# A change to a kernel

A Trainium2 kernel in raw Bass for eight cores. Each change is traced through the code before it is run; then its result is given, and at the end why.

## The inputs

From the reference program:

~~~python
kernel_name = 'mk_xattn_ffn_d2_seqx_r8_77def8'
~~~

The reference program's inputs, by name, type and shape, before any split over the cores:

~~~text
x: float32 [4, 512, 128]
ctx_1024: float32 [4, 32, 128]
mask_BxS2_bk0: bool [4, 32]
L0_xattn_qkv_w: float32 [384, 128]
L0_xattn_qkv_b: float32 [384]
L0_xattn_sa_out_w: float32 [128, 128]
L0_xattn_sa_out_b: float32 [128]
L0_xattn_in_proj_w: float32 [384, 128]
L0_xattn_in_proj_b: float32 [384]
L0_xattn_mha_out_w: float32 [128, 128]
L0_xattn_mha_out_b: float32 [128]
L0_xattn_lin1_w: float32 [512, 128]
L0_xattn_lin1_b: float32 [512]
L0_xattn_lin2_w: float32 [128, 512]
L0_xattn_lin2_b: float32 [128]
L0_xattn_ln1_g: float32 [128]
L0_xattn_ln1_b: float32 [128]
L0_xattn_ln2_g: float32 [128]
L0_xattn_ln2_b: float32 [128]
L0_xattn_ln3_g: float32 [128]
L0_xattn_ln3_b: float32 [128]
L0_ffn_gate_w: float32 [128, 8]
L0_ffn_gate_b: float32 [8]
L0_ffn_w1: float32 [8, 128, 128]
L0_ffn_b1: float32 [8, 128]
L0_ffn_w2: float32 [8, 128, 128]
L0_ffn_b2: float32 [8, 128]
L1_xattn_ln_x_w: float32 [128]
L1_xattn_ln_x_b: float32 [128]
L1_xattn_ln_l_w: float32 [128]
L1_xattn_ln_l_b: float32 [128]
L1_xattn_Wq: float32 [128, 512]
L1_xattn_Wkv: float32 [128, 1024]
L1_xattn_q_scale: float32 [64]
L1_xattn_k_scale: float32 [64]
L1_xattn_Wo: float32 [512, 128]
L1_xattn_ln_o_w: float32 [128]
L1_xattn_ln_o_b: float32 [128]
L1_ffn_gate_weight: float32 [32, 128]
L1_ffn_e_score_correction_bias: float32 [32]
L1_ffn_experts_gate_up: float32 [32, 128, 128]
L1_ffn_experts_down: float32 [32, 128, 64]
L1_ffn_shared_gate_w: float32 [128, 128]
L1_ffn_shared_up_w: float32 [128, 128]
L1_ffn_shared_down_w: float32 [128, 128]
~~~

## The kernel

This version passes the check below. Parts that the changes do not touch are left out, as marked.

~~~python
from contextlib import ExitStack
import concourse.bass as bass
from concourse import mybir
F32, F16, U8 = mybir.dt.float32, mybir.dt.float16, mybir.dt.uint8
ALU = mybir.AluOpType
ACT = mybir.ActivationFunctionType
AX = mybir.AxisListType
P = 128
CORES, B, S, M = 8, 4, 512, 32
HALVES = CORES // B
SH = S // HALVES
NT = SH // P
KT = S // P
H0, D0 = 8, 16
FF = 512
FC = FF // P
E0, K0 = 8, 2
H1, D1 = 8, 64
INNER = H1 * D1
PAIRS = H1 // 2
HG = P // M
GROUPS = H1 // HG
E1, I1 = 32, 64
EP = E1 // 2
PLANES = EP + 1
NG, TG, K1 = 8, 4, 6
GS = E1 // NG
ROUTE_SCALE = 2.5
SIM_SCALE = 8.0
EPS = 1e-5
L2_EPS = 1e-12
SENT = -3.0e38
PICK = 3.0e38
MASKED = 1.0e30
EXP_ROOM = 80.0
WS = 2.0 ** 10
AS = 2.0 ** 6
DS = 1.0 / (WS * AS)
QS = 2.0 ** 8
KS = 2.0 ** 5
PARTS = 2
QUAD = 32
OWN, OTHER, LATE, SETUP = 0, 1, 2, 3
SLAB_I = [("ident", P)]
SLAB_A = [("head_of_row", H0), ("own_group", H1),
# ... lines 46 to 49 left out
SLAB_F = [("lin1T", FF), ("lin2T", FC * P), ("gate_w", E0)]
SLAB_E = [("w1", E0 * P), ("w2", E0 * P)]
SLAB_K = [("Wk", INNER), ("Wv", INNER), ("Wq", INNER)]
PIECE = 512
SLAB_G = [(nm + str(k), PIECE) for k in range(EP * P // PIECE) for nm in ("gateT", "upT")] + [("shared", 2 * P)]
SLAB_D = [("Wo", PAIRS * P), ("route_wT", E1), ("downT", EP * P), ("sh_downT", P)]
SLABS = [SLAB_I, SLAB_A, SLAB_K, SLAB_F, SLAB_E, SLAB_G, SLAB_D]
IN_I, IN_A, IN_K, IN_F, IN_E, IN_G, IN_D = range(len(SLABS))
ROWS = [("sa_b", P), ("mha_b", P), ("lin2_b", P), ("ln3_g", P), ("ln3_b", P), ("lno_w", P), ("lno_b", P),
        ("gate_b", E0), ("route_b", E1), ("q_scale", D1), ("k_scale", D1)]
PIECES = [("w1", IN_E, 0, E0 * P), ("Wk", IN_K, 0, INNER), ("Wv", IN_K, 0, INNER), ("Wq", IN_K, 0, INNER)]
FIRST_G = len(PIECES)
PIECES += [(nm, IN_G, 0, n) for nm, n in SLAB_G]
SPLIT = SLAB_E[:1] + SLAB_K
ITEMS = [("ctx", 0, 0)] + [("own", h, kp) for kp in range(KT // 2) for h in range(H1)]
FIRST_ITEMS = 1 + H1
LAG = 2
OF_GROUP = [[n for n, i in enumerate(ITEMS) if i[0] == "own" and i[1] // HG == g] for g in range(GROUPS)]
GROUP_START, GROUP_END = [z[0] for z in OF_GROUP], [z[-1] for z in OF_GROUP]
DV = D1 + 1
SLOTS = 3
SIM_BANK = [n % 2 if n < FIRST_ITEMS else n % 3 for n in range(len(ITEMS))]
def last_user(slots, n):
    return max((m for m in range(n) if slots[m] == slots[n]), default=None)
FU_SLOTS = 8
EARLY = 7
AHEAD = 4
ROUTE_STEPS = 4
ORDER_TEXT = """
    own.x_stats other.x_stats set.fold_w own.x_norm other.x_norm set.fold_bias own.x_turn set.context_kv other.x_turn
    set.ctx_stats own.fold other.fold own.n1_norm set.query_keys set.ctx_norm set.bias_halves set.consts own.n1_turn
    set.ctx_turn set.value_out own.scores other.n1_norm set.ctx_rows1 set.ctx_unit own.probs other.n1_turn
    other.scores other.probs own.probs_turn set.ctx_scaled own.ca own.n2_norm set.split/1 set.ctx_halves set.split/4
    other.probs_turn other.ca own.n2_turn own.lin1 set.split/5 other.n2_norm set.split/2 own.lin2 set.ctx_turn1
    own.n3_norm other.n2_turn set.b2_parts set.split/0 own.y_norm other.lin1 set.shift set.split/6 own.y_turn
    own.gate0 own.hidden/0 own.hidden/1 other.lin2 own.out/0 own.hidden/2 own.out/1 own.hidden/3 other.n3_norm
    own.out/2 own.hidden/4 own.out/3 other.y_norm own.hidden/5 set.split/7 own.out/4 other.y_turn own.hidden/6
    own.out/5 other.gate0 own.hidden/7 set.split/8 own.out/6 other.hidden/0 own.out/7 other.hidden/1 own.moe_back
    other.out/0 other.hidden/2 set.split/3 other.out/1 other.hidden/3 own.lat_norm other.out/2 own.lat_turn
    other.hidden/4 other.out/3 own.q_rows other.hidden/5 own.k_rows other.out/4 own.k_high/0 other.hidden/6
    own.k_low/0 own.k_high/1 own.q_unit/0 other.out/5 own.q_unit/1 own.k_low/1 other.hidden/7 own.k_turn/0
    own.k_turn/1 own.q_low/0 own.q_low/1 own.k_norm other.out/6 own.q_turn/0 own.q_turn/1 own.v_rows
    other.out/7 other.moe_back late.attn/0 other.lat_norm late.attn/1 other.lat_turn late.attn/2 late.attn/3
    other.k_rows other.k_high/0 other.k_low/0 other.k_high/1 late.attn/4 late.attn/5 other.k_norm other.k_low/1
    other.v_rows late.attn/6 set.split/9 other.k_turn/0 other.k_turn/1 late.attn/7 late.attn/8 late.attn/9
    late.attn/10 late.attn/11 late.attn/12 late.attn/13 late.attn/14 late.attn/15 late.attn/16 late.attn/17
    late.wo_first late.attn/18 set.split/10 set.split/11 late.wo late.no_norm set.split/12 late.z_norm late.z_turn
    late.route late.pick/0 late.gate_up/0 late.pick/1 late.gate_up/1 late.gate_up/2 late.gate_up/3 late.pick/2
    late.pick/3 late.comb1_turn late.gate_up/4 late.down/0 late.gate_up/5 late.down/1 late.gate_up/6 late.down/2
    late.down/3 late.down/4 late.gate_up/7 late.down/5 late.gate_up/8 late.down/6 late.gate_up/9 late.down/7
    late.gate_up/10 late.down/8 late.gate_up/11 late.down/9 late.gate_up/12 late.down/10 late.gate_up/13 late.down/11
    late.gate_up/14 late.down/12 late.gate_up/15 late.down/13 late.gate_up/16 late.down/14 late.down/15 late.down/16
    late.down/17 late.ffn_back
"""
def steps(text):
    out = []
    for word in text.split():
        stream, step = word.split(".")
        name, *k = step.split("/")
        k = tuple(int(z) for z in k)
        of = {"own": OWN, "other": OTHER, "late": LATE, "set": SETUP}[stream]
        out.append((of, (name, *k) if k or of == SETUP else name))
    return out
ORDER = steps(ORDER_TEXT)
SPLIT_ORDER = [step[1] for stream, step in ORDER if stream == SETUP and step[0] == "split"]
def width(cols):
    return sum(n for _, n in cols)
def offsets(cols):
    at, out = 0, {}
    for name, n in cols:
        out[name] = (at, n)
        at += n
    return out
def named(step):
    return step if isinstance(step, tuple) else (step, 0)
def two_layer_kernel(nc, x, ctx_in, ctxT_in, mask, slabs_in, rows, b2_in, sel0_in, sel1_in, out):
    with ExitStack() as stack:
        def sb(name, shape, dt=F32):
            return stack.enter_context(nc.sbuf_tensor("s_" + name, shape, dt))
        def sem(name):
            return stack.enter_context(nc.semaphore(name))
        def per_half(name):
            return [sem(f"{name}_{s}") for s in ("own", "other")]
        def per_stream(name):
            return [sem(f"{name}_{s}") for s in ("own", "other", "late")]
        X0 = sb("X0", [P, 2, SH])
        xb = sb("xb", [P, 2, SH])
        X = sb("X", [P, 3, SH])
# ... lines 138 to 169 left out
        scor, sfc, comb1 = (sb(n, [P, NT, E1]) for n in ("scor", "sfc", "comb1"))
        grp, hitg = (sb(n, [P, NT, NG + 8]) for n in ("grp", "hitg"))
        cand, hit1 = (sb(n, [P, NT, E1 + 8]) for n in ("cand", "hit1"))
        mx1, topg, top1 = (sb(n, [P, NT, 8]) for n in ("mx1", "topg", "top1"))
        csum = sb("csum", [P, NT])
        part1 = sb("part1", [P, NT, PARTS, E1], F16)
        comb1T = sb("comb1T", [PARTS * E1, SH], F16)
        fg = er[:, 0]
        fu_copy = sb("fu_copy", [P, 2, SH])
        fa = pr[:, :, :].rearrange("p s (j t) -> p (s j) t", j=2)
        Y = sb("Y", [P, SH])
        warm = sb("warm", [1, 1])
        gbuf = sb("gbuf", [P, PIECE + width(SLAB_G)])
        slab = [gbuf[:, PIECE:] if s is SLAB_G else sb("slab%d" % k, [P, width(s)])[:, :] for k, s in enumerate(SLABS)]
        RW = sb("RW", [P, width(ROWS)])
        halves = sb("halves", [P, 2, width(SPLIT)], F16)
        where = {name: slab[k][:, at:at + n] for k, s in enumerate(SLABS) for name, (at, n) in offsets(s).items()}
        row = {name: RW[:, at:at + n] for name, (at, n) in offsets(ROWS).items()}
        split_at = offsets(SPLIT)
        def W(name, k=None, n=P):
            return where[name] if k is None else where[name][:, k * n:(k + 1) * n]
        def W16(name, part, k=0, n=P):
            at = split_at[name][0] + k * n
            return halves[:, part, at:at + n]
        def piece16(piece, part):
            nm, _, c0, cols = PIECES[piece]
            if piece < FIRST_G:
                return halves[:, part, split_at[nm][0] + c0:split_at[nm][0] + c0 + cols]
            at = 2 * PIECE * (piece - FIRST_G) + part * cols
            return gbuf[:, :].bitcast(F16)[:, at:at + cols]
        def plane16(which, p, part):
            if p == EP:
                return piece16(len(PIECES) - 1, part)[:, which * P:(which + 1) * P]
            per = PIECE // P
            return piece16(FIRST_G + 2 * (p // per) + which, part)[:, p % per * P:(p % per + 1) * P]
        ident = W("ident")
        id16 = sb("id16", [P, P], F16)
        b2 = sb("b2", [PARTS * E0, P])
        b2p, b2_low = sb("b2p", [PARTS * E0, P], F16), sb("b2_low", [PARTS * E0, P], F16)
        sel0 = sb("sel0", [PARTS * E0, E0 * P], F16)
        sel1 = sb("sel1", [PARTS * E1, EP * P], F16)
        maskb = sb("maskb", [P, 1], U8)
        mhalf = sb("mhalf", [P, H1])
        lnl_as = sb("lnl_as", [P, 2])
        ones = sb("ones", [2 * QUAD, P], F16)
        bias_rows = sb("bias_rows", [2 * QUAD, 2 * P + H0 * M], F16)
        FOLD_B, LIN2_B, QUERY_B = bias_rows[:, 0:P], bias_rows[:, P:2 * P], bias_rows[:, 2 * P:]
        foldT = sb("foldT", [P, P])
        fold_row = sb("fold_row", [1, P])
        ctx_rows, ctxT = sb("ctx_rows", [M, P]), sb("ctxT", [P, M])
        cstat, cmv, cve, crstd = (sb(n, [M, w]) for n, w in (("cstat", 6), ("cmv", 2), ("cve", 1), ("crstd", 1)))
        ctx_nrm, ctx_nT = sb("ctx_nrm", [M, P]), sb("ctx_nT", [P, HG, M])
        kT0, vT0 = sb("kT0", [P, M]), sb("vT0", [P, M])
        Kb, Vb = sb("Kb", [P, H0 * M]), sb("Vb", [P, H0 * M])
        QK = sb("QK", [P, H0 * M])
# ... lines 225 to 234 left out
        shift, mb = sb("shift", [P, 1]), sb("mb", [P, 1])
        PS = stack.enter_context(nc.psum_tensor("PS", [P, 8, 512], F32))
        TR, RS, SA, SB_ = 0, 1, 2, 3
        def bank(hf, which):
            return PS[:, 4 * hf + which, :]
        TURNED_K = [(RS, TR), (SA, SB_)]
        PROBS = [SB_, SA]
        HIDDEN = [SA, SB_, TR, RS]
        EXPERT, EXPERT_OUT = [SA, TR], [RS, SB_]
        SIM = [bank(0, SA), bank(0, SB_), bank(1, SA)]
        PV = [[bank(g, RS), bank(g, TR)] for g in range(GROUPS)]
        OUT_TURN = bank(1, SB_)
        GATE_PS, UP_PS = [bank(0, SA), bank(0, SB_)], [bank(0, RS), bank(1, TR)]
        WEIGHT_PS, FFN_PS = [bank(1, SA), bank(1, SB_)], bank(1, RS)
        def both(src, k):
            return src[:, (k % 2) * SH:(k % 2 + 1) * SH]
        def one(src):
            return src[:, 0:SH]
        x_loaded = per_half("x_loaded")
        ctx_in_sb, small_in, rows_in = sem("ctx_in_sb"), sem("small_in"), sem("rows_in")
# ... lines 255 to 258 left out
        ctx_stats, ctx_rstd, ctx_nrm_ready, ctxT_psum, ctx_feat, kv0_psum, kvb_ready = (sem(n) for n in (
            "ctx_stats", "ctx_rstd", "ctx_nrm_ready", "ctxT_psum", "ctx_feat", "kv0_psum", "kvb_ready"))
# ... lines 261 to 265 left out
        FOLD_W, FOLD_ROW = 1, 2
# ... lines 267 to 275 left out
        SCORES, TURNED = 1, 2
        CENTRED, PROBS_READY = 1, 2
        EXPED, PT0_READY, PT1_READY = 1, 2, 3
        GATE, WEIGHTS = 1, 2
        lin1_psum, hid_act, hid_dve = per_half("lin1_psum"), per_half("hid_act"), per_half("hid_dve")
        gate_psum = per_stream("gate_psum")
        comb_ready, combT_ready = sem("comb_ready"), sem("combT_ready")
# ... lines 283 to 287 left out
        q_psum, sqq_ready, ssq_ready, rnq_ready, q_used, q_high, q_low, qT_psum, qT_ready, qB_ready = (
            sem(n) for n in (
            "q_psum", "sqq_ready", "ssq_ready", "rnq_ready", "q_used", "q_high", "q_low", "qT_psum", "qT_ready",
                             "qB_ready"))
        sim_psum, exp_done, pv_done, group_psum, arow_ready, aT_psum, aT_ready, sig_ready = (sem(n) for n in (
            "sim_psum", "exp_done", "pv_done", "group_psum", "arow_ready", "aT_psum", "aT_ready", "sig_ready"))
        lno_ready, b2_split = sem("lno_ready"), sem("b2_split")
        g_psum, u_psum, w1_psum, silu_ready, u_copied, early_gated, u_gated, act_ready, ffn_psum, y_ready = (
            sem(n) for n in ("g_psum", "u_psum", "w1_psum", "silu_ready", "u_copied", "early_gated", "u_gated",
                             "act_ready", "ffn_psum", "y_ready"))
        qb_ready, lin2_b_ready, zeroed = sem("qb_ready"), sem("lin2_b_ready"), sem("zeroed")
        qks_ready, kcf_ready, kc_high = sem("qks_ready"), sem("kcf_ready"), sem("kc_high")
        def gated_plane(p):
            return (early_gated, p + 1) if p < EARLY else (u_gated, p - EARLY + 1)
        def up_free(p):
            return (u_copied, p + 1) if p < EARLY else (u_gated, p - EARLY + 1)
        block = stack.enter_context(nc.Block())
        def tile(t):
            return slice(t * P, (t + 1) * P)
        @block.sync
        def _(sp):
            def rows_of(dram):
                return dram.rearrange("(p t) f -> p (t f)", p=P)
            sp.dma_start(X0[:, OWN, :], rows_of(x[OWN])).then_inc(x_loaded[OWN], 16)
            sp.dma_start(slab[IN_A], slabs_in[IN_A]).then_inc(slab_in[IN_A], 16)
            sp.dma_start(X0[:, OTHER, :], rows_of(x[OTHER])).then_inc(x_loaded[OTHER], 16)
            sp.dma_start(RW[:, :], rows[0, :].partition_broadcast(P)).then_inc(rows_in, 16)
            for k in (IN_K, IN_F, IN_E):
                sp.dma_start(slab[k], slabs_in[k]).then_inc(slab_in[k], 16)
            sp.dma_start(sel0[:, :], sel0_in).then_inc(small_in, 16)
            sp.dma_start(b2[:, :], b2_in).then_inc(small_in, 16)
            sp.dma_start(maskb[:, :], mask).then_inc(small_in, 16)
            sp.dma_start(slab[IN_G], slabs_in[IN_G]).then_inc(slab_in[IN_G], 16)
            sp.dma_start(sel1[:, :], sel1_in).then_inc(small_in, 16)
            sp.dma_start(slab[IN_D], slabs_in[IN_D]).then_inc(slab_in[IN_D], 16)
            sp.wait_ge(b2_split, 1)
            sp.dma_start(b2p[E0:PARTS * E0, :], b2_low[E0:PARTS * E0, :]).then_inc(b2_ready, 16)
            sp.wait_ge(y_ready, 1)
            sp.dma_start(rows_of(out), Y[:, :]).then_inc(stored, 16)
            sp.wait_ge(stored, 16)
        SMALL_IN = 64
        @block.tensor
        def _(pe):
            mm = nc.tensor.matmul
            def turn(dst, src):
                for t in range(NT):
                    last = nc.tensor.transpose(dst[:, tile(t)], src[:, tile(t)], ident)
                return last
            def turn16(dst, src):
                to = dst.bitcast(F16).rearrange("p (h k) -> p h k", k=P)
                for h in range(H1):
                    last = nc.tensor.transpose(to[:, h, :], src[:, h, :], id16[:, :])
                return last
            def mm3(dst, stat_parts, mov_parts):
                mm(dst, stat_parts[0], mov_parts[0], start=True, stop=False)
                mm(dst, stat_parts[0], mov_parts[1], start=False, stop=False)
                return mm(dst, stat_parts[1], mov_parts[0], start=False, stop=True)
            def set_up(name):
                if name == "fold_w":
                    pe.wait_ge(slab_in[IN_A], 16)
                    mm(bank(1, RS)[:, 0:P], W("sa_wv"), W("sa_oT"), start=True, stop=True).then_inc(fold_psum, 1)
                elif name == "fold_bias":
                    pe.wait_ge(slab_in[IN_A], 16)
                    mm(bank(1, SB_)[0:1, 0:P], W("sa_bv"), W("sa_oT"), start=True, stop=True).then_inc(fold_psum, 1)
                elif name == "context_kv":
                    pe.wait_ge(slab_in[IN_A], 16)
                    pe.wait_ge(ctx_in_sb, 32)
                    mm(bank(1, SA)[:, 0:M], W("wkT"), ctxT[:, :], start=True, stop=True)
                    mm(bank(1, SA)[:, M:2 * M], W("wvT"), ctxT[:, :], start=True, stop=True).then_inc(kv0_psum, 1)
                elif name == "ctx_turn":
                    pe.wait_ge(slab_in[IN_I], 16)
                    pe.wait_ge(ctx_nrm_ready, 1)
                    nc.tensor.transpose(bank(0, SB_)[:, 0:M], ctx_nrm[:, :], ident[0:M, 0:M]).then_inc(ctxT_psum, 1)
                elif name == "query_keys":
                    pe.wait_ge(kvb_ready, KEYS0)
                    mm(bank(0, SA)[:, 0:H0 * M], W("wq"), Kb[:, :], start=True, stop=True)
                    mm(bank(1, SA)[0:1, 0:H0 * M], W("bq"), Kb[:, :], start=True, stop=True).then_inc(qkv_psum, 1)
                elif name == "value_out":
                    pe.wait_ge(kvb_ready, VALUES0)
                    pe.wait_ge(fold_row_ready, 1)
                    for g in range(2):
                        last = mm(bank(1, SB_)[:, tile(g)], Vb[:, tile(g)], W("mha_oT"), start=True, stop=True)
                    last.then_inc(qkv_psum, 1)
                elif name == "ctx_rows1":
                    pe.wait_ge(slab_in[IN_K], 16)
                    pe.wait_ge(ctx_feat, 1)
                    src = ctx_nT[:, :, :].rearrange("p j m -> p (j m)")
                    pe.wait_ge(qk_ready, 2)
                    mm(bank(1, SA), src, W("Wk"), start=True, stop=True).then_inc(ctx1_psum, 1)
                    pe.wait_ge(vp_ready, 1)
                    mm(bank(1, SB_), src, W("Wv"), start=True, stop=True).then_inc(ctx1_psum, 1)
                elif name == "ctx_turn1":
                    pe.wait_ge(id_ready, 1)
                    pe.wait_ge(kc16_ready, 1)
                    pe.wait_ge(attn0_act[OTHER], PT1_READY)
                    turn16(bank(1, SA), kc16).then_inc(ctx1_psum, 1)
            def half(h, step):
                name, k = named(step)
                def to_feat(n):
                    pe.wait_ge(nrm_ready[h], n)
                    turn(bank(h, TR), nrm[:, h, :]).then_inc(nrmT_psum[h], 1)
                def rows_product(src, weights, ready, bias=None):
                    for t in range(NT):
                        for j, (s, w) in enumerate(zip(src, weights)):
                            if t == 0:
                                for r, value in ready.get(j, []):
                                    pe.wait_ge(r, value)
                            last = mm(bank(h, RS)[:, tile(t)], s[:, tile(t)], w, start=(j == 0),
                                      stop=(bias is None and j == len(src) - 1))
                        if bias is not None:
                            last = mm(bank(h, RS)[:, tile(t)], ones[:, :], bias, start=False, stop=True)
                    return last
# ... lines 400 to 465 left out
                elif name == "out":
                    if k == 0:
                        pe.wait_ge(b2_ready, 16)
                        pe.wait_ge(small_in, SMALL_IN)
                    if k == 1:
                        pe.wait_ge(gate_read[h], 1)
                    if k >= 2:
                        pe.wait_ge(summed[h], NT * (k - 1))
                    dst = bank(h, EXPERT_OUT[k % 2])
                    mm(one(dst).rearrange("p (t c) -> p t c", t=NT), sel0[:, tile(k)],
                       b2p[:, :].unsqueeze(1).broadcast_to([PARTS * E0, NT, P]), start=True, stop=False)
                    pe.wait_ge(relu_ready[h], k + 1)
                    for t in range(NT):
                        last = mm(dst[:, tile(t)], er[:, h, k % 2, tile(t)], W("w2", k), start=False, stop=(t == NT - 1))
                    last.then_inc(down_done[h], 1)
                elif name == "lat_turn":
                    to_feat(5)
# ... lines 483 to 499 left out
                elif name == "q_turn":
                    pe.wait_ge(q_low, k + 1)
                    pe.wait_ge(kA_ready[h], k + 1)
                    turn16(bank(h, (RS, TR)[k]), q16[:, k]).then_inc(qT_psum, 1)
            def values(n):
                kind, h, kp = ITEMS[n]
# ... lines 506 to 520 left out
            def turn_group(g):
                pe.wait_ge(arow_ready, g + 1)
                if g > 0:
                    pe.wait_ge(aT_ready, g)
                for q in range(PAIRS // GROUPS):
                    for t in range(NT):
                        at = (g * PAIRS // GROUPS + q) * P
                        last = nc.tensor.transpose(both(OUT_TURN, q)[:, tile(t)], arow[:, t, at:at + P], ident)
                last.then_inc(aT_psum, 1)
            def output_product(g):
                pe.wait_ge(aT_ready, g + 1)
                n = PAIRS // GROUPS
                for t in range(NT):
                    for q in range(g * n, (g + 1) * n):
                        last = mm(bank(0, TR)[:, tile(t)], aT[:, q, tile(t)], W("Wo", q), start=(t + q == 0),
                                  stop=(t == NT - 1 and q == PAIRS - 1))
                return last
            def late(step):
# ... lines 539 to 606 left out
                elif name == "down":
                    if k < EP:
                        if k == 0:
                            pe.wait_ge(combT_ready, 1)
                        if k >= 2:
                            pe.wait_ge(act_ready, k - 1)
# ... lines 613 to 618 left out
                            last = mm(FFN_PS[:, tile(t)], fa[:, p % 3, tile(t)],
                                      W("downT", p) if p < EP else W("sh_downT"),
                                      start=(p + t == 0), stop=(p == PLANES - 1 and t == NT - 1))
                        last.then_inc(ffn_psum, 1)
            for stream, step in ORDER:
                if stream == SETUP:
                    set_up(step[0])
                elif stream == LATE:
                    late(step)
                else:
                    half(stream, step)
        @block.scalar
        def _(act):
            def copy(dst, src, scale=1.0):
                return nc.scalar.activation(dst, src, ACT.Copy, scale=scale)
            def affine(dst, src, scale, bias):
                return nc.scalar.activation(dst, src, ACT.Identity, bias=bias, scale=scale)
            def set_up(name, piece=None):
                if name == "ctx_turn":
                    act.wait_ge(slab_in[IN_A], 16)
                    act.wait_ge(ctxT_psum, 1)
                    src = bank(0, SB_)[:, 0:M].unsqueeze(1).broadcast_to([P, HG, M])
                    affine(ctx_nT[:, :, :], src, W("lnx_w"), W("lnx_b")).then_inc(ctx_feat, 1)
                elif name == "query_keys":
                    act.wait_ge(qkv_psum, KEYS0)
                    copy(QK[:, :], bank(0, SA)[:, 0:H0 * M]).then_inc(qk_ready, 1)
                    copy(qb_row[:, :], bank(1, SA)[0:1, 0:H0 * M]).then_inc(qk_ready, 1)
                elif name == "ctx_rows1":
                    act.wait_ge(ctx1_psum, KEYS1)
                    nc.scalar.activation(sqc, bank(1, SA), ACT.Square).then_inc(kc_copied, 1)
                    copy(kcf, bank(1, SA)).then_inc(kc_copied, 1)
                elif name == "ctx_scaled":
                    act.wait_ge(kcf_ready, 1)
                    copy(kc16[:, :, 0:D1], kcf.rearrange("p (h d) -> p h d", d=D1)).then_inc(kc_high, 1)
                elif name == "split":
                    nm, s, c0, cols = PIECES[piece]
                    act.wait_ge(slab_in[s], 16)
                    if piece > FIRST_G:
                        act.wait_ge(low_done_g, piece - FIRST_G)
                    copy(piece16(piece, 0), W(nm)[:, c0:c0 + cols], WS).then_inc(high_done, 1)
# ... lines 659 to 723 left out
            def out_turned(g):
                act.wait_ge(aT_psum, g + 1)
                n = PAIRS // GROUPS
                copy(aT[:, g * n:(g + 1) * n, :].rearrange("p q s -> p (q s)"), OUT_TURN).then_inc(aT_ready, 1)
            def late(step):
                name, k = named(step)
                if name == "attn":
                    if k < len(ITEMS):
                        act.wait_ge(sim_psum, k + 1)
                        scale = SIM_SCALE / (QS * QS)
                        if ITEMS[k][0] == "ctx":
                            act.wait_ge(shift_ready, 1)
                            nc.scalar.activation(pc[:, :], SIM[SIM_BANK[k]], ACT.Exp, bias=mb[:, :], scale=scale)\
                                .then_inc(exp_done, 1)
                        else:
                            if k > SLOTS:
                                act.wait_ge(pv_done, k - SLOTS)
                            _, hd, kp = ITEMS[k]
                            if kp * 2 % NT == 0 and hd == 0:
                                act.wait_ge(rnk_ready[2 * kp // NT], NT)
                            for j in range(2):
                                hf, t = divmod(2 * kp + j, NT)
                                last = nc.scalar.activation(both(pr[:, k % SLOTS, :], j), both(SIM[SIM_BANK[k]], j), ACT.Exp,
                                                            bias=shift[:, :], scale=rnk[:, hf, t, hd:hd + 1])
                            last.then_inc(exp_done, 1)
                    if k - LAG - 1 in GROUP_END:
                        out_turned(GROUP_END.index(k - LAG - 1))
                elif name == "wo":
                    out_turned(GROUPS - 1)
                    nc.scalar.activation(warm[:, :], ident[0:1, 0:1], ACT.Sigmoid)
                elif name == "z_turn":
                    act.wait_ge(nrmT_psum[LATE], 1)
                    copy(feat[:, LATE, :], bank(1, TR)[:, 0:SH]).then_inc(feat_ready[LATE], 1)
                    copy(xh[:, LATE, :], bank(1, TR)[:, 0:SH], AS).then_inc(feat_ready[LATE], 1)
                elif name == "route":
                    act.wait_ge(gate_psum[LATE], GATE)
                    nc.scalar.activation(scor[:, :, :], bank(1, SB_)[:, 0:NT * E1].rearrange(
                        "p (t e) -> p t e", e=E1), ACT.Sigmoid).then_inc(sig_ready, 1)
                elif name == "comb1_turn":
                    act.wait_ge(gate_psum[LATE], WEIGHTS)
                    copy(comb1T[:, :], bank(0, TR).bitcast(F16)[0:PARTS * E1, 0:SH]).then_inc(combT_ready, 1)
                elif name == "gate_up":
                    act.wait_ge(g_psum, k + 1)
                    if k >= 2:
                        act.wait_ge(*gated_plane(k - 2))
                    nc.scalar.activation(fg[:, k % 2, :], one(GATE_PS[k % 2]), ACT.Silu, scale=DS).then_inc(silu_ready, 1)
                    if k < EARLY:
                        act.wait_ge(u_psum, k + 1)
                        copy(fu_copy[:, k % 2, :], one(UP_PS[k % 2]), DS).then_inc(u_copied, 1)
            act.dma_start(slab[IN_I], slabs_in[IN_I]).then_inc(slab_in[IN_I], 16)
            act.dma_start(ctx_rows[:, :], ctx_in).then_inc(ctx_in_sb, 16)
# ... lines 775 to 783 left out
        def _(pool):
            g = nc.gpsimd
            steps = [0]
            def then(ins):
                steps[0] += 1
                ins.then_inc(pool_step, 1)
                pool.wait_ge(pool_step, steps[0])
            def wide(r):
                return r.unsqueeze(1).broadcast_to([P, NT, P])
            def rows3(z):
                return z.rearrange("p (t f) -> p t f", f=P)
            def set_up(name, piece=None):
                if name == "ctx_stats":
                    pool.wait_ge(ctx_stats, 1)
                    g.tensor_tensor(crstd[:, :], cve[:, :], mhalf[0:M, 0:1], ALU.pow).then_inc(ctx_rstd, 1)
                    pool.wait_ge(ctx_rstd, 1)
                elif name == "context_kv":
                    pool.wait_ge(rows_in, 16)
                    g.tensor_tensor(qks[:, :], row["q_scale"], row["k_scale"], ALU.mult).then_inc(qks_ready, 1)
                elif name == "value_out":
                    g.tensor_copy(vc[:, :, D1:DV], W("own_group").unsqueeze(2)).then_inc(vc_ones, 1)
                elif name == "ctx_unit":
                    pool.wait_ge(ssc_ready, 1)
                    then(g.tensor_tensor(nnc[:, :], ssc[:, :], mhalf[:, :], ALU.pow))
                    then(g.tensor_scalar(nnc[:, :], nnc[:, :], 1.0 / L2_EPS, QS, ALU.min, ALU.mult))
                    g.tensor_tensor(rnc[:, :], nnc[:, :], W("own_group"), ALU.mult).then_inc(rnc_ready, 1)
                elif name == "ctx_scaled":
                    pool.wait_ge(rnc_ready, 1)
                    pool.wait_ge(qks_ready, 1)
                    pool.wait_ge(kc_copied, 2)
                    k3 = kcf.rearrange("p (h d) -> p h d", d=D1)
                    then(g.tensor_tensor(k3, k3, rnc[:, :].unsqueeze(2).broadcast_to([P, H1, D1]), ALU.mult))
                    g.tensor_tensor(k3, k3, qks[:, :].unsqueeze(1).broadcast_to([P, H1, D1]), ALU.mult)\
                        .then_inc(kcf_ready, 1)
                elif name == "b2_parts":
                    g.memset(vt[:, :, :, D1:DV].rearrange("p t h d -> p (t h) d"), 1.0).then_inc(vt_ones, 1)
                elif name == "split":
                    nm, _, _, _ = PIECES[piece]
                    pool.wait_ge(high_done, 1 + SPLIT_ORDER.index(piece))
                    if nm in ("Wk", "Wv"):
                        pool.wait_ge(ctx1_psum, VALUES1)
                    then(g.tensor_scalar(W(nm), W(nm), WS, 1.0, ALU.mult, ALU.mult))
                    g.tensor_tensor(piece16(piece, 1), W(nm), piece16(piece, 0), ALU.subtract)\
                        .then_inc(low_done if piece < FIRST_G else low_done_g, 1)
            def rsqrt_var(s, n):
                pool.wait_ge(stats_ready[s], n)
                g.tensor_tensor(rstd[:, s, :], ve[:, s, :], mhalf[:, 0:NT], ALU.pow).then_inc(rstd_ready[s], 1)
            def half(h, step):
# ... lines 832 to 846 left out
                elif name == "q_rows":
                    for t in range(NT):
                        pool.wait_ge(ssq_ready, t + 1)
                        then(g.tensor_tensor(nnq[:, t, :], ssq[:, t, :], mhalf[:, :], ALU.pow))
                        g.tensor_scalar(rnq[:, t, :], nnq[:, t, :], DS / L2_EPS, QS, ALU.min, ALU.mult)\
                            .then_inc(rnq_ready, 1)
            def late(step):
                name, k = named(step)
                if step == ("attn", FIRST_ITEMS):
                    pool.wait_ge(stats_ready[OWN], 6)
                    g.tensor_tensor(rows3(o_base[:, :]), rows3(X[:, OWN, :]), wide(row["lno_b"]), ALU.add)\
                        .then_inc(lno_ready, 1)
                elif name == "wo":
                    rsqrt_var(LATE, 1)
                elif name == "no_norm":
                    rsqrt_var(LATE, 2)
                elif name == "gate_up" and k < EARLY:
                    pool.wait_ge(u_copied, k + 1)
                    pool.wait_ge(silu_ready, k + 1)
                    g.tensor_tensor(fu[:, k % FU_SLOTS, :], fg[:, k % 2, :], fu_copy[:, k % 2, :], ALU.mult)\
                        .then_inc(early_gated, 1)
            g.memset(ones[:, :], 1.0)
            g.memset(bias_rows[:, :], 0.0).then_inc(zeroed, 1)
            pool.wait_ge(zeroed, 1)
            then(g.memset(mhalf[:, :], -0.5))
            for tile_ in (rt0, top0):
                g.memset(tile_[:, :, :, :].rearrange("p h t e -> p (h t e)"), SENT)
            for tile_ in (grp, topg, cand, top1):
                g.memset(tile_[:, :, :].rearrange("p t e -> p (t e)"), SENT)
            for stream, step in ORDER:
                if stream == SETUP:
                    set_up(*step)
                elif stream == LATE:
                    late(step)
                else:
                    half(stream, step)
        @block.vector
        def _(dve):
            v = nc.vector
            steps = [0]
            def then(ins):
                steps[0] += 1
                ins.then_inc(dve_step, 1)
                dve.wait_ge(dve_step, steps[0])
            def rows3(z):
                return z.rearrange("p (t f) -> p t f", f=P)
            def heads(z):
                return z.rearrange("p (h d) -> p h d", d=D1)
            def swap_halves(dst, src):
                v.tensor_copy(dst[0:D1], src[D1:P])
                return v.tensor_copy(dst[D1:P], src[0:D1])
            def two_parts(parts, value):
                then(v.tensor_copy(parts[0], value))
                return v.tensor_tensor(parts[1], value, parts[0], ALU.subtract)
            def row_halves(dst, src):
                then(v.tensor_copy(dst[0:1, :], src))
                return v.tensor_tensor(dst[QUAD:QUAD + 1, :], src, dst[0:1, :], ALU.subtract)
            def set_up(name, piece=None):
# ... lines 905 to 907 left out
                elif name == "ctx_stats":
                    dve.wait_ge(ctx_in_sb, 32)
                    then(v.bn_stats(cstat[:, :], ctx_rows[:, :]))
                    then(v.bn_aggr(cmv[:, :], cstat[:, :]))
                    v.tensor_scalar(cve[:, :], cmv[:, 1:2], EPS, None, ALU.add).then_inc(ctx_stats, 1)
                elif name == "fold_w":
                    dve.wait_ge(slab_in[IN_I], 16)
                    dve.wait_ge(fold_psum, FOLD_W)
                    v.tensor_tensor(foldT[:, :], bank(1, RS)[:, 0:P], ident, ALU.add).then_inc(foldT_ready, 1)
                    at = offsets(SLAB_A)["lnl_w"][0]
                    v.tensor_scalar(lnl_as[:, :], slab[IN_A][:, at:at + 2], AS, None, ALU.mult).then_inc(lnl_ready, 1)
# ... lines 919 to 944 left out
                    dve.wait_ge(rows_in, 16)
                    v.scalar_tensor_tensor(Vp[:, :, :], row["mha_b"].unsqueeze(1).broadcast_to([P, 2, P]), 1.0 / H0,
                                           bank(1, SB_)[:, 0:2 * P].rearrange("p (g c) -> p g c", c=P), ALU.mult, ALU.add)\
                        .then_inc(vp_ready, 1)
                elif name == "b2_parts":
                    dve.wait_ge(small_in, SMALL_IN)
                    two_parts([b2p[:, :], b2_low[:, :]], b2[:, :]).then_inc(b2_split, 1)
                elif name == "ctx_rows1":
                    dve.wait_ge(ctx1_psum, VALUES1)
                    v.tensor_tensor(vc[:, :, 0:D1], heads(bank(1, SB_)), W("own_group").unsqueeze(2).broadcast_to(
                        [P, H1, D1]), ALU.mult).then_inc(vc_ready, 1)
                elif name == "ctx_unit":
                    dve.wait_ge(kc_copied, 1)
# ... lines 958 to 962 left out
                elif name == "ctx_turn1":
                    dve.wait_ge(ctx1_psum, KEYS1_TURNED)
                    v.tensor_copy(kc[:, :, :].rearrange("p h k -> p (h k)"), bank(1, SA).bitcast(F16)).then_inc(kc_ready, 1)
                elif name == "shift":
                    dve.wait_ge(small_in, SMALL_IN)
                    dve.wait_ge(qks_ready, 1)
                    then(v.tensor_reduce(shift[:, :], qks[:, :], AX.X, ALU.max, apply_absolute_value=True))
                    then(v.tensor_scalar(shift[:, :], shift[:, :], SIM_SCALE, -EXP_ROOM, ALU.mult, ALU.add))
                    v.tensor_scalar(mb[:, :], maskb[:, :], 1.0, MASKED, ALU.subtract, ALU.mult)
                    then(v.tensor_scalar(shift[:, :], shift[:, :], 0.0, -1.0, ALU.max, ALU.mult))
                    v.tensor_scalar(mb[:, :], mb[:, :], shift[:, :], None, ALU.add).then_inc(shift_ready, 1)
            def stats(s, src, twice=False):
                for t in range(NT):
                    last = v.bn_stats(stat[:, s, t, :], src[:, tile(t)])
                then(last)
                for t in range(NT):
                    last = v.bn_aggr(mv[:, s, t, :], stat[:, s, t, :])
                then(last)
                gain, add = (1.0 + EPS, EPS * EPS) if twice else (1.0, EPS)
                v.tensor_scalar(ve[:, s, :], mv[:, s, :, 1], gain, add, ALU.mult, ALU.add).then_inc(stats_ready[s], 1)
            def normalise(s, n, src):
                dve.wait_ge(rstd_ready[s], n)
                for t in range(NT):
                    last = v.tensor_scalar(nrm[:, s, tile(t)], src[:, tile(t)], mv[:, s, t, 0:1], rstd[:, s, t:t + 1],
                                           ALU.subtract, ALU.mult)
                last.then_inc(nrm_ready[s], 1)
            def centre_gain(s, src, gain):
                for t in range(NT):
                    last = v.scalar_tensor_tensor(nrm[:, s, tile(t)], src[:, tile(t)], mv[:, s, t, 0:1], gain,
                                                  ALU.subtract, ALU.mult)
                then(last)
            def add_normalised(s, n, to):
                dve.wait_ge(rstd_ready[s], n)
                for t in range(NT):
                    last = v.scalar_tensor_tensor(X[:, s, tile(t)], nrm[:, s, tile(t)], rstd[:, s, t:t + 1],
                                                  to[:, tile(t)], ALU.mult, ALU.add)
                then(last)
            def product_stats(h, n):
                dve.wait_ge(prod_psum[h], n)
                stats(h, bank(h, RS))
            def pick(k, values, n, mx, top, hit):
                for t in range(NT):
                    last = v.max(mx[:, t, :], values[:, t, 0:n])
                then(last)
                then(v.tensor_copy(top[:, :, 0:k], mx[:, :, 0:k]))
                for t in range(NT):
                    last = v.match_replace(hit[:, t, 0:n + 8 - k], top[:, t, :], values[:, t, 0:n + 8 - k], PICK)
                then(last)
# ... lines 1011 to 1193 left out
def kernel(**inputs):
# ... lines 1195 to 1199 left out
    def col(v):
        return np.ascontiguousarray(np.asarray(v).reshape(-1, P).T)
    def chunks(m):
        return m.reshape(-1, P, m.shape[1]).transpose(1, 0, 2).reshape(P, -1)
# ... lines 1204 to 1235 left out
    sel0 = np.arange(E0)[:, None] == np.repeat(np.arange(E0), P)[None]
    sel1 = np.arange(E1)[:, None] == np.repeat(np.arange(E1), I1)[None]
    shared = {
        **{"slab%d" % k: np.concatenate([part[n] for n, _ in s], axis=1) for k, s in enumerate(SLABS)},
        "rows": np.concatenate([a[across[n]] for n, _ in ROWS])[None], "b2": np.tile(a["L0_ffn_b2"], (PARTS, 1)),
        "sel0": np.tile(sel0, (PARTS, 1)).astype(f16), "sel1": np.tile(sel1, (PARTS, 1)).astype(f16),
    }
    maps = []
    for c in range(CORES):
        b, own = divmod(c, HALVES)
        xs = a["x"][b].reshape(HALVES, SH, P)
        mine = {"x": np.stack([xs[own], xs[1 - own]]), "ctx": a["ctx_1024"][b], "ctxT": a["ctx_1024"][b].T,
                "mask": np.tile(a["mask_BxS2_bk0"][b][:, None], (HG, 1)), **shared}
# ... lines 1249 to 1251 left out
    d = {k: nc.dram_tensor(k, z.shape, mybir.dt.from_np(z.dtype), kind="ExternalInput").ap() for k, z in maps[0].items()}
    out = nc.dram_tensor("out", (SH, P), F32, kind="ExternalOutput").ap()
# ... lines 1254 to 1258 left out
~~~

## The check

Each version is built for the chip and then run in the instruction-level simulator with its race detector on. The run must end, and the outputs must be finite and agree with the reference within bounds. A version can fail by a data race, a semaphore race, a deadlock, NaN or inf, wrong values, a read of memory that it has not written, or a refusal by the build. The simulator fills memory that was never written with NaN and refuses most reads of bytes that still belong to an earlier tile.

## Change 1, to the kernel above

~~~diff
--- before.py
+++ after.py
@@ -73,15 +73,17 @@
     return max((m for m in range(n) if slots[m] == slots[n]), default=None)
 FU_SLOTS = 8
 EARLY = 7
+SPINS = [12, 4, 3, 4, 3, 6, 5, 2, 16]
 AHEAD = 4
 ROUTE_STEPS = 4
 ORDER_TEXT = """
-    own.x_stats other.x_stats set.fold_w own.x_norm other.x_norm set.fold_bias own.x_turn set.context_kv other.x_turn
-    set.ctx_stats own.fold other.fold own.n1_norm set.query_keys set.ctx_norm set.bias_halves set.consts own.n1_turn
+    set.spin/0 own.x_stats other.x_stats set.fold_w own.x_norm other.x_norm set.fold_bias set.spin/1 own.x_turn set.context_kv other.x_turn
+    set.ctx_stats own.fold other.fold own.n1_norm set.query_keys set.spin/2 set.ctx_norm set.bias_halves set.consts own.n1_turn
     set.ctx_turn set.value_out own.scores other.n1_norm set.ctx_rows1 set.ctx_unit own.probs other.n1_turn
-    other.scores other.probs own.probs_turn set.ctx_scaled own.ca own.n2_norm set.split/1 set.ctx_halves set.split/4
+    set.spin/3 other.scores set.spin/4 other.probs own.probs_turn set.ctx_scaled own.ca own.n2_norm set.split/1 set.ctx_halves set.split/4
     other.probs_turn other.ca own.n2_turn own.lin1 set.split/5 other.n2_norm set.split/2 own.lin2 set.ctx_turn1
-    own.n3_norm other.n2_turn set.b2_parts set.split/0 own.y_norm other.lin1 set.shift set.split/6 own.y_turn
+    own.n3_norm other.n2_turn set.b2_parts set.split/0 own.y_norm set.spin/5 other.lin1 set.spin/6 set.shift set.split/6 own.y_turn
+    set.spin/7
     own.gate0 own.hidden/0 own.hidden/1 other.lin2 own.out/0 own.hidden/2 own.out/1 own.hidden/3 other.n3_norm
     own.out/2 own.hidden/4 own.out/3 other.y_norm own.hidden/5 set.split/7 own.out/4 other.y_turn own.hidden/6
     own.out/5 other.gate0 own.hidden/7 set.split/8 own.out/6 other.hidden/0 own.out/7 other.hidden/1 own.moe_back
@@ -93,7 +95,7 @@
     other.k_rows other.k_high/0 other.k_low/0 other.k_high/1 late.attn/4 late.attn/5 other.k_norm other.k_low/1
     other.v_rows late.attn/6 set.split/9 other.k_turn/0 other.k_turn/1 late.attn/7 late.attn/8 late.attn/9
     late.attn/10 late.attn/11 late.attn/12 late.attn/13 late.attn/14 late.attn/15 late.attn/16 late.attn/17
-    late.wo_first late.attn/18 set.split/10 set.split/11 late.wo late.no_norm set.split/12 late.z_norm late.z_turn
+    late.wo_first late.attn/18 set.split/10 set.split/11 late.wo set.spin/8 late.no_norm set.split/12 late.z_norm late.z_turn
     late.route late.pick/0 late.gate_up/0 late.pick/1 late.gate_up/1 late.gate_up/2 late.gate_up/3 late.pick/2
     late.pick/3 late.comb1_turn late.gate_up/4 late.down/0 late.gate_up/5 late.down/1 late.gate_up/6 late.down/2
     late.down/3 late.down/4 late.gate_up/7 late.down/5 late.gate_up/8 late.down/6 late.gate_up/9 late.down/7
@@ -173,12 +175,13 @@
         mx1, topg, top1 = (sb(n, [P, NT, 8]) for n in ("mx1", "topg", "top1"))
         csum = sb("csum", [P, NT])
         part1 = sb("part1", [P, NT, PARTS, E1], F16)
-        comb1T = sb("comb1T", [PARTS * E1, SH], F16)
+        comb1T = sb("comb1T", [P, SH], F16)
         fg = er[:, 0]
         fu_copy = sb("fu_copy", [P, 2, SH])
         fa = pr[:, :, :].rearrange("p s (j t) -> p (s j) t", j=2)
         Y = sb("Y", [P, SH])
         warm = sb("warm", [1, 1])
+        idle_src = sb("idle_src", [P, 512], F16)
         gbuf = sb("gbuf", [P, PIECE + width(SLAB_G)])
         slab = [gbuf[:, PIECE:] if s is SLAB_G else sb("slab%d" % k, [P, width(s)])[:, :] for k, s in enumerate(SLABS)]
         RW = sb("RW", [P, width(ROWS)])
@@ -205,14 +208,14 @@
         ident = W("ident")
         id16 = sb("id16", [P, P], F16)
         b2 = sb("b2", [PARTS * E0, P])
-        b2p, b2_low = sb("b2p", [PARTS * E0, P], F16), sb("b2_low", [PARTS * E0, P], F16)
-        sel0 = sb("sel0", [PARTS * E0, E0 * P], F16)
-        sel1 = sb("sel1", [PARTS * E1, EP * P], F16)
+        b2p, b2_low = sb("b2p", [P, P], F16), sb("b2_low", [PARTS * E0, P], F16)
+        sel0 = sb("sel0", [P, E0 * P], F16)
+        sel1 = sb("sel1", [P, EP * P], F16)
         maskb = sb("maskb", [P, 1], U8)
         mhalf = sb("mhalf", [P, H1])
         lnl_as = sb("lnl_as", [P, 2])
-        ones = sb("ones", [2 * QUAD, P], F16)
-        bias_rows = sb("bias_rows", [2 * QUAD, 2 * P + H0 * M], F16)
+        ones = sb("ones", [P, P], F16)
+        bias_rows = sb("bias_rows", [P, 2 * P + H0 * M], F16)
         FOLD_B, LIN2_B, QUERY_B = bias_rows[:, 0:P], bias_rows[:, P:2 * P], bias_rows[:, 2 * P:]
         foldT = sb("foldT", [P, P])
         fold_row = sb("fold_row", [1, P])
@@ -291,7 +294,7 @@
                              "qB_ready"))
         sim_psum, exp_done, pv_done, group_psum, arow_ready, aT_psum, aT_ready, sig_ready = (sem(n) for n in (
             "sim_psum", "exp_done", "pv_done", "group_psum", "arow_ready", "aT_psum", "aT_ready", "sig_ready"))
-        lno_ready, b2_split = sem("lno_ready"), sem("b2_split")
+        lno_ready, b2_split, idle_ready, padded = (sem(n) for n in ("lno_ready", "b2_split", "idle_ready", "padded"))
         g_psum, u_psum, w1_psum, silu_ready, u_copied, early_gated, u_gated, act_ready, ffn_psum, y_ready = (
             sem(n) for n in ("g_psum", "u_psum", "w1_psum", "silu_ready", "u_copied", "early_gated", "u_gated",
                              "act_ready", "ffn_psum", "y_ready"))
@@ -314,11 +317,12 @@
             sp.dma_start(RW[:, :], rows[0, :].partition_broadcast(P)).then_inc(rows_in, 16)
             for k in (IN_K, IN_F, IN_E):
                 sp.dma_start(slab[k], slabs_in[k]).then_inc(slab_in[k], 16)
-            sp.dma_start(sel0[:, :], sel0_in).then_inc(small_in, 16)
+            sp.wait_ge(padded, 1)
+            sp.dma_start(sel0[0:PARTS * E0, :], sel0_in).then_inc(small_in, 16)
             sp.dma_start(b2[:, :], b2_in).then_inc(small_in, 16)
             sp.dma_start(maskb[:, :], mask).then_inc(small_in, 16)
             sp.dma_start(slab[IN_G], slabs_in[IN_G]).then_inc(slab_in[IN_G], 16)
-            sp.dma_start(sel1[:, :], sel1_in).then_inc(small_in, 16)
+            sp.dma_start(sel1[0:PARTS * E1, :], sel1_in).then_inc(small_in, 16)
             sp.dma_start(slab[IN_D], slabs_in[IN_D]).then_inc(slab_in[IN_D], 16)
             sp.wait_ge(b2_split, 1)
             sp.dma_start(b2p[E0:PARTS * E0, :], b2_low[E0:PARTS * E0, :]).then_inc(b2_ready, 16)
@@ -342,8 +346,16 @@
                 mm(dst, stat_parts[0], mov_parts[0], start=True, stop=False)
                 mm(dst, stat_parts[0], mov_parts[1], start=False, stop=False)
                 return mm(dst, stat_parts[1], mov_parts[0], start=False, stop=True)
-            def set_up(name):
-                if name == "fold_w":
+            def set_up(name, k=0):
+                if name == "spin":
+                    to = {5: bank(0, SA), 6: bank(0, SA), 7: bank(0, SA), 8: bank(1, RS)}.get(k, bank(0, SB_))
+                    if k == 0:
+                        pe.wait_ge(idle_ready, 1)
+                    if k == 3:
+                        pe.wait_ge(ctx_feat, 1)
+                    for _ in range(SPINS[k]):
+                        mm(to, idle_src[:, 0:P], idle_src[:, :], start=True, stop=True)
+                elif name == "fold_w":
                     pe.wait_ge(slab_in[IN_A], 16)
                     mm(bank(1, RS)[:, 0:P], W("sa_wv"), W("sa_oT"), start=True, stop=True).then_inc(fold_psum, 1)
                 elif name == "fold_bias":
@@ -473,7 +485,7 @@
                         pe.wait_ge(summed[h], NT * (k - 1))
                     dst = bank(h, EXPERT_OUT[k % 2])
                     mm(one(dst).rearrange("p (t c) -> p t c", t=NT), sel0[:, tile(k)],
-                       b2p[:, :].unsqueeze(1).broadcast_to([PARTS * E0, NT, P]), start=True, stop=False)
+                       b2p[:, :].unsqueeze(1).broadcast_to([P, NT, P]), start=True, stop=False)
                     pe.wait_ge(relu_ready[h], k + 1)
                     for t in range(NT):
                         last = mm(dst[:, tile(t)], er[:, h, k % 2, tile(t)], W("w2", k), start=False, stop=(t == NT - 1))
@@ -622,7 +634,7 @@
                         last.then_inc(ffn_psum, 1)
             for stream, step in ORDER:
                 if stream == SETUP:
-                    set_up(step[0])
+                    set_up(*step)
                 elif stream == LATE:
                     late(step)
                 else:
@@ -761,7 +773,7 @@
                         "p (t e) -> p t e", e=E1), ACT.Sigmoid).then_inc(sig_ready, 1)
                 elif name == "comb1_turn":
                     act.wait_ge(gate_psum[LATE], WEIGHTS)
-                    copy(comb1T[:, :], bank(0, TR).bitcast(F16)[0:PARTS * E1, 0:SH]).then_inc(combT_ready, 1)
+                    copy(comb1T[0:PARTS * E1, :], bank(0, TR).bitcast(F16)[0:PARTS * E1, 0:SH]).then_inc(combT_ready, 1)
                 elif name == "gate_up":
                     act.wait_ge(g_psum, k + 1)
                     if k >= 2:
@@ -869,6 +881,10 @@
             g.memset(bias_rows[:, :], 0.0).then_inc(zeroed, 1)
             pool.wait_ge(zeroed, 1)
             then(g.memset(mhalf[:, :], -0.5))
+            g.memset(sel0[:, :], 0.0)
+            g.memset(b2p[:, :], 0.0)
+            g.memset(comb1T[:, :], 0.0)
+            g.memset(sel1[:, :], 0.0).then_inc(padded, 1)
             for tile_ in (rt0, top0):
                 g.memset(tile_[:, :, :, :].rearrange("p h t e -> p (h t e)"), SENT)
             for tile_ in (grp, topg, cand, top1):
@@ -883,6 +899,7 @@
         @block.vector
         def _(dve):
             v = nc.vector
+            v.memset(idle_src[:, :], 0.0).then_inc(idle_ready, 1)
             steps = [0]
             def then(ins):
                 steps[0] += 1
@@ -948,7 +965,7 @@
                         .then_inc(vp_ready, 1)
                 elif name == "b2_parts":
                     dve.wait_ge(small_in, SMALL_IN)
-                    two_parts([b2p[:, :], b2_low[:, :]], b2[:, :]).then_inc(b2_split, 1)
+                    two_parts([b2p[0:PARTS * E0, :], b2_low[:, :]], b2[:, :]).then_inc(b2_split, 1)
                 elif name == "ctx_rows1":
                     dve.wait_ge(ctx1_psum, VALUES1)
                     v.tensor_tensor(vc[:, :, 0:D1], heads(bank(1, SB_)), W("own_group").unsqueeze(2).broadcast_to(
~~~

### Trace

1. Hunks in order.
 - `SPINS` has nine counts; `ORDER_TEXT` gains `set.spin/0` to `set.spin/8`.
 - `comb1T` goes from 64 to 128 partitions; `idle_src` [128, 512] F16 is new.
 - `b2p`, `sel0`, `sel1`, `ones`, `bias_rows` become 128 partitions high.
 - Semaphores `idle_ready` and `padded` are new.
 - Sync waits `padded` before the `sel0` DMA; the `sel0` and `sel1` DMAs are cut to 16 and 64 rows.
 - PE `set_up` takes `k` and gains the spin branch: banks (0,SB_), (0,SA), (1,RS).
 - The bias product in `out` broadcasts `b2p` at 128 partitions.
 - The ACT copy of `comb1T` is cut to rows 0-63.
 - Pool adds four memsets, the last incrementing `padded`.
 - DVE adds the `idle_src` memset and cuts the `b2p` write to rows 0-15.

2. Parsing. "set.spin/3" becomes `(SETUP, ("spin", 3))`. PE now calls `set_up(*step)`: `("fold_w",)` leaves k=0, and `("split", 4)` passes k=4 and matches no printed PE branch. ACT and Pool take `(name, piece)` and no printed branch names "spin". `SPLIT_ORDER` filters on "split", so its positions do not move. The head of the DVE chain is left out. `SPINS[0..8]` covers every k.

3. Operand legality of a spin: stationary `idle_src[:, 0:P]` is [128,128] F16, moving is [128,512] F16, output is [128,512] F32, or 2048 bytes, exactly one bank. Both operands are zeros, written by DVE's first instruction, which increments `idle_ready`. PE waits for 1 at k=0, the first step in its order, so all later spins follow that wait. The buffer has no other writer in the printed lines.

4. Spins 0, 1, 2 on bank(0,SB_). Is anything live there? Earlier PE steps write bank(1,RS) at `fold_w`, bank(1,SB_) at `fold_bias`, bank(1,SA) at `context_kv`, and bank(0,SA) with bank(1,SA) at `query_keys`. Turns go to TR and `rows_product` goes to RS. The first named user of bank(0,SB_) is `ctx_turn`, after spin/2. The Trainium skill's page on PSUM states that matmuls start and complete in program order, so the zeros land before the transpose. Nothing reads the bank between. This closes.

5. Spins 3 and 4, same bank. ACT reads `bank(0, SB_)[:, 0:M]` in `ctx_turn` and increments `ctx_feat`. Spin/3 waits `pe.wait_ge(ctx_feat, 1)`, and spin/4 comes after it on the same queue. The bank collision with that reader is closed.
 The harder question: do `own.scores` and `own.probs`, between `ctx_turn` and spin/3, use the bank? `PROBS = [SB_, SA]` could be indexed by half or by token-row group. The body is left out. `ctx_turn1` waits `attn0_act[OTHER]` for `PT1_READY` before bank(1,SA). Under indexing by group, group 1's turned probabilities sit in SA and group 0's in SB_, first written at `own.probs_turn`, after spin/4. Under indexing by half, own could sit in bank(0,SB_), and the wait would fit that too. No printed line decides it. This is the one residual place, and nothing printed shows a fault.

6. Spins 5, 6, 7 on bank(0,SA). `HIDDEN = [SA, SB_, TR, RS]` is the layout of `lin1`; its results reach SBUF through `hid_act`/`hid_dve`. `own.lin2` consumes all FF chunks and precedes spin/5 on PE, so the drain of bank(0,SA) would have been waited for there; those waits are left out. The next named user is `own.hidden/0` through `EXPERT = [SA, TR]`, after spin/7. `own.y_turn` between spins 6 and 7 goes to TR. `other.lin1` is in banks of half 1. `split` and `shift` touch SBUF only in the printed branches. No live contents appear.

7. Spin 8 on bank(1,RS), which is `PV[1][0]` and `FFN_PS`. Group 1's sums are read on the way to `arow`. `turn_group(1)` waits `arow_ready` ≥ 2, and `output_product(1)` waits `aT_ready` ≥ 2, which ACT gives only after `aT_psum` 2. ACT's `wo` step performs that last `out_turned`. PE's `late` body for `wo` is left out, but it has to run this product before spin/8 for z to exist. The Wo product itself is in bank(0,TR), and z's turn is in bank(1,TR). The first `down` matmul has `start=(p + t == 0)`, so it clears the bits spin/8 set over the whole bank and overwrites. Later tiles find clear bits and overwrite. This closes for the printed lines.

8. Written bits elsewhere: each spin has `start=True`, leaving bits set in its bank. Does a later group start without a clear? The printed first users, the transpose in `ctx_turn` and `down`, each begin with a clear: a start flag for `down`, while the fp32 transpose overwrites as it did before. Zeros would be harmless under accumulation in any case: 0 + x = x. This cannot alter values.

9. The taller operands. `ones` is all 1.0 and `bias_rows` is all 0 from full-height memsets, so contraction rows 64-127 add 1.0 × 0 = 0. `zeroed` still comes from the later of the two memsets. `ones[:, :]` against a bias slice is 128 by 128 partitions in `rows_product`. Uses on left-out lines cannot be seen.

10. Does `padded` cover the first three new memsets, when only `sel1`'s memset increments? The Trainium skill's page on TensorE calls GPSIMD strict FIFO per Q7, and the one on GPSIMD says an instruction completes only when all eight cores are done. Each core has therefore finished its share of `sel0`, `b2p` and `comb1T` before its share of `sel1`. These memsets read nothing, so the page's warning on one core reading another's partitions does not apply.

11. Ordering of real data over the zeros. `sel0` rows 0-15 and `sel1` rows 0-63 are DMAed after `sp.wait_ge(padded, 1)`. `small_in` still totals 4 × 16 = 64 = `SMALL_IN`. DVE writes `b2p[0:16]` only after `small_in` 64, which lies behind `padded`; the later DMA of rows 8-15 waits `b2_split`. PE at `out/0` waits `b2_ready` 16 and `small_in` 64 and reads 128 rows: 16 data and 112 zeros in both operands. The product is unchanged. The broadcast `[P, NT, P]` matches the 128-row `sel0`.

12. `comb1T`: ACT's copy of rows 0-63 waits `gate_psum[LATE]`, far down a chain that passed `small_in` on PE and hence `padded`. Rows 64-127 are zeros, as are those of `sel1`. NaN times zero is avoided because both sides are written. The weight product itself is left out; both operands grew together.

13. Could the new Sync wait close a cycle? The printed Pool prologue before `padded` has only its own waits: `zeroed` and the `pool_step` of `mhalf`. Neither depends on DMAs. X0, the A, K, F, E slabs and the rows are issued before the wait. `padded` rises once, waited at 1; `idle_ready` likewise. Spin/3's wait is already implied by the `ctx_feat` wait in `ctx_rows1`. No cycle forms.

14. Space: taller tiles cost no more bytes per partition, because fewer partitions still reserve the bytes on all 128. Growth is 1024 bytes for `idle_src`. The total cannot be formed.

15. Weighing. No certain fault was found. The riskiest new access is spin/3 into bank(0,SB_): its known reader is closed by `pe.wait_ge(ctx_feat, 1)`, with a remaining doubt over the left-out scores bank, which would give a race or wrong values. The padding is closed by `padded` and `small_in`. The forecast is that the version passes.

Verdict before the run: it passes the check (chance of passing: 82 in 100).

### Result

The version passed the check.

## Why change 1 passed

A near version failed with a data race:

~~~text
RaceCondition: Serialization hazard (Pool instruction with Q7 core 4 writing SBUF partitions 64-79 then Pool instruction with Q7 core 0 writing SBUF partitions 64-79): the earlier instruction is Pool instruction #9 and engine Pool is only synchronized with Pool instructions through #7 when the current instruction issues; two Q7 cores both reading, or both writing, the same 16 SBUF partitions at the same time can corrupt data and hang the Pool engine (seen on trn2 hardware). Make the Pool engine wait for the earlier instruction's completion before it issues the current one.
Earlier instruction:
I-1324 :  PL Memset out=[dt.float16@s_b2p_set:[[128, 128], [1, 128]]] mode=Const constant=0 
[cut]
~~~

From that version to this one:

~~~diff
--- before.py
+++ after.py
@@ -884,6 +884,6 @@
             g.memset(sel0[:, :], 0.0)
             g.memset(b2p[:, :], 0.0)
-            g.memset(comb1T[P // 2:P, :], 0.0)
-            g.memset(sel1[P // 2:P, :], 0.0).then_inc(padded, 1)
+            g.memset(comb1T[:, :], 0.0)
+            g.memset(sel1[:, :], 0.0).then_inc(padded, 1)
             for tile_ in (rt0, top0):
                 g.memset(tile_[:, :, :, :].rearrange("p h t e -> p (h t e)"), SENT)
~~~

The most fragile place is the run of Pool memsets that follows `then(g.memset(mhalf[:, :], -0.5))`, which has no wait between its members. The rule comes from the message: two Q7 cores writing the same 16 SBUF partitions at once can corrupt data and hang the engine. The cores are counted from the operand's start partition.

In this version `g.memset(comb1T[:, :], 0.0)` and `g.memset(sel1[:, :], 0.0)` start at partition 0, as do `sel0[:, :]` and `b2p[:, :]`. Core 4 therefore owns partitions 64-79 in all four. The Trainium skill's per-core FIFO then keeps each core's writes in order without a semaphore.

The near version used `comb1T[P // 2:P, :]` and `sel1[P // 2:P, :]`, which start at 64, so core 0 writes 64-79 there. The message names core 4 of the `s_b2p_set` memset as the earlier writer and core 0 as the later; the later instruction is cut and is likely the `comb1T` memset. Nothing waited after `b2p`: Pool was synchronized only through #7, and `b2p` is #9.

The same per-core order lets the single increment of `padded` on `sel1` cover the three memsets before it.

The trace in hindsight. The forecast was right. Step 10 decided the Pool run, but only partly: it used per-core FIFO and the completion of all eight cores, and set aside the warning about reads. It did not test two cores writing the same partitions, nor name the common start at partition 0 that keeps each core on its own share. Steps 5, 6, 7, 9 and 12 rested partly on left-out lines. The pass settles, for the simulator, step 5's doubt over bank(0,SB_), step 6's drain of bank(0,SA), step 7's late readers and step 14's space total. It settles nothing about the chip.

To carry over. When Pool memsets of different tensors are added back to back with no wait between them, compare the start partitions of their operands: where two of them cover the same 16 partitions, a different start maps another Q7 core onto those partitions, so the two writes can collide and need a wait or an explicit drain between them.
